# Conditional residual matmul: the DVE-transposed tile as a fixed index, matrix load order, first-batch DVE order and the final tile's two-bank product

A Trainium2 kernel in raw Bass, reviewed for correctness before it was run.

## The reference

~~~python
import numpy as np
import jax
import jax.numpy as jnp
def _softmax(x, axis=-1):
    return jax.nn.softmax(x, axis=axis)
def _gelu(x):
    return jax.nn.gelu(x, approximate=True)
def _silu(x):
    return jax.nn.silu(x)
def _sigmoid(x):
    return jax.nn.sigmoid(x)
def _layernorm(x, axis=-1, eps=1e-05):
    m = jnp.mean(x, axis=axis, keepdims=True)
    v = jnp.var(x, axis=axis, keepdims=True)
    return (x - m) / jnp.sqrt(v + eps)
def _scatter_add(tgt, idx, src, axis=0):
    return tgt.at[idx].add(src)
def _segment_sum(src, seg, n):
    return jax.ops.segment_sum(src, seg, n)
kernel_name = 'mk_cond_resid_d1_seqx_r2_a8e0ed'
def setup_inputs(seed: int=0):
    np.random.seed(seed)
    _w = jnp.asarray
    def _rec_inputs():
        import jax
        import jax.numpy as jnp
        _rk = jax.random.key(seed)
        x = -0.0001546 + 1 * jax.random.normal(jax.random.fold_in(_rk, 1), (8, 512, 512), jnp.float32)
        _lenS = 512 - jax.random.randint(jax.random.fold_in(_rk, 7), (8,), 0, max(1, 512 // 4) + 1, jnp.int32)
        _lenS2 = 512 - jax.random.randint(jax.random.fold_in(_rk, 8), (8,), 0, max(1, 512 // 4) + 1, jnp.int32)
        itok_B_1_98 = jax.random.randint(jax.random.fold_in(_rk, 11), (8,), 1, 99, jnp.int32)
        return (x, itok_B_1_98)
    x, itok_B_1_98 = _rec_inputs()
    def _L0_cond_setup():
        import jax, jax.numpy as jnp
        import numpy as np
        B = 128
        D = 512
        K = 100
        key = jax.random.key(seed)
        kx, kt, ks = jax.random.split(key, 3)
        x = jax.random.normal(kx, (B, D, D), dtype=jnp.float32)
        T = jax.random.normal(kt, (K, D, D), dtype=jnp.float32)
        fwd_steps = jax.random.randint(ks, (B,), 1, K + 1, dtype=jnp.int64)
        return {'x': x, 'fwd_steps': fwd_steps, 'T': T}
    _L0_cond_all = _L0_cond_setup()
    _L0_cond_in = {k: v for k, v in _L0_cond_all.items() if k in ('T',)}
    del _L0_cond_all
    return {'x': x, 'itok_B_1_98': itok_B_1_98, 'L0_cond_T': _L0_cond_in['T']}
def reference(x, itok_B_1_98, L0_cond_T):
    import jax
    import jax.numpy as jnp
    def _L0_cond_ref(x, fwd_steps, T):
        import jax, jax.numpy as jnp
        import numpy as np
        B = 128
        D = 512
        K = 100
        Tb = T[fwd_steps - 1]
        return jnp.einsum('bij,bjk->bik', Tb, x)
    x = x + _L0_cond_ref(x, itok_B_1_98, L0_cond_T)
    return x
_drawn_inputs = setup_inputs
def setup_inputs(seed=0):
    import zlib
    import numpy as np
    out = dict(_drawn_inputs(seed))
    spreads = {}
    factors = {}
    for name, (base, spread) in spreads.items():
        noise = np.random.default_rng([zlib.crc32(name.encode()), seed]).standard_normal(out[name].shape)
        drawn = base * np.exp(spread * noise) if base else spread * noise
        out[name] = jnp.asarray(drawn.astype(out[name].dtype))
    for name, factor in factors.items():
        out[name] = (out[name] * factor).astype(out[name].dtype)
    return out
~~~

## The kernel before

This version passed the check below.

~~~python
import concourse.bass as bass
from concourse import mybir
from contextlib import ExitStack
def cond_resid(nc, x, itok, T, out):
    fp32 = mybir.dt.float32
    fp32r = mybir.dt.float32r
    ALU = mybir.AluOpType
    COPY = mybir.ActivationFunctionType.Copy
    B, D, _ = x.shape
    K = T.shape[0]
    P = 128
    N = D // P
    S = 2
    Q = 32
    G = P // Q
    AHEAD = 2
    BY_DVE = (3,)
    BY_PE = tuple(n for n in range(N) if n not in BY_DVE)
    RUNS = sum(n - 1 not in BY_PE for n in BY_PE)
    RADIX = 4096.0
    LEAN = 1.0 - 0.5 / RADIX
    WARM, REWARM = 10, 1
    x_rows = x.rearrange("b (p n) k -> b p n k", n=N)
    out_rows = out.rearrange("b (p n) k -> b p n k", n=N)
    T_rows = T.rearrange("t (p n) j -> t p n j", n=N)
    T_cols = T.rearrange("t (m q n) (g c) -> t n g q m c", q=Q, n=N, g=G)
    itok_row = itok.rearrange("(a b) -> a b", a=1)
    ctx = ExitStack()
    with ctx:
        sb = lambda name, shape, dt: ctx.enter_context(nc.sbuf_tensor(name, shape, dt))
        ps = lambda name, shape: ctx.enter_context(nc.psum_tensor(name, shape, fp32))
        sem = lambda name: ctx.enter_context(nc.semaphore(name))
        x_sb = [sb(f"x_sb{s}", [P, N, D], fp32) for s in range(S)]
        T_sb = [sb(f"T_sb{s}", [P, len(BY_PE), D], fp32) for s in range(S)]
        T_cols_sb = [[sb(f"T_cols_sb{s}_{n}", [P, G, P], fp32) for n in BY_DVE] for s in range(S)]
        xH = [sb(f"xH{s}", [P, N, D], fp32r) for s in range(S)]
        xL = [sb(f"xL{s}", [P, N, D], fp32r) for s in range(S)]
        xD = [sb(f"xD{s}", [P, N, D], fp32r) for s in range(S)]
        TH = [sb(f"TH{n}", [P, N, P], fp32r) for n in range(N)]
        TH_r = [sb(f"TH_r{n}", [P, N, P], fp32r) for n in range(N)]
        TL = [sb(f"TL{n}", [P, N, P], fp32r) for n in range(N)]
        TD_r = [sb(f"TD_r{n}", [P, N, P], fp32r) for n in range(N)]
        rest = [sb(f"rest{i}", [P, D], fp32) for i in range(2)]
        out_sb = [sb(f"out_sb{n}", [P, D], fp32) for n in range(N)]
        eye = sb("eye", [P, P], fp32)
        turned_ps = [ps(f"turned_ps{i}", [P, N, P]) for i in range(AHEAD)]
        turned_sb = [sb(f"turned_sb{n}", [P, N, P], fp32) for n in BY_DVE]
        turned = [turned_sb[BY_DVE.index(n)] if n in BY_DVE else turned_ps[n % AHEAD] for n in range(N)]
        same = [ps(f"same{i}", [P, D]) for i in range(2)]
        diff = [ps(f"diff{i}", [P, D]) for i in range(2)]
        xH_copy = [ps(f"xH_copy{i}", [P, D]) for i in range(2)]
        eye_step = sem("eye_step")
        x_loaded = [[sem(f"x_loaded{s}_{n}") for n in range(N)] for s in range(S)]
        first_T_loaded = [sem(f"first_T_loaded{n}") for n in range(N)]
        T_loaded = [sem(f"T_loaded{s}") for s in range(S)]
        T_cols_loaded = [sem(f"T_cols_loaded{s}") for s in range(S)]
        turned_by_pe = sem("turned_by_pe")
        turned_by_dve = sem("turned_by_dve")
        TH_ready = sem("TH_ready")
        TL_ready = sem("TL_ready")
        TD_ready = sem("TD_ready")
        xH_ready = sem("xH_ready")
        xH_copied = sem("xH_copied")
        first_xL_ready = [sem(f"first_xL_ready{n}") for n in range(N)]
        xL_ready = sem("xL_ready")
        xD_ready = sem("xD_ready")
        same_ready = sem("same_ready")
        diff_ready = sem("diff_ready")
        rest_ready = sem("rest_ready")
        sum_ready = sem("sum_ready")
        stored = [sem(f"stored{n}") for n in range(N)]
        block = ctx.enter_context(nc.Block())
        def batches(eng, step):
            for s in range(S):
                step(s, s, True, False)
            with eng.Fori(1, B // S - 1) as pair:
                for s in range(S):
                    step(pair * S + s, s, False, False)
            for s in range(S):
                step(B - S + s, s, False, s == S - 1)
        def of(rows, b):
            return rows[b] if isinstance(b, int) else rows[bass.ds(b, 1)].rearrange("a p n k -> (a p) n k")
        def parts_of_tile(last, n):
            h = 2 if last and n == N - 1 else 1
            return [slice(i * D // h, (i + 1) * D // h) for i in range(h)]
        def after(ahead, b, s, n):
            k, n = divmod(n + ahead, N)
            return b + k, (s + k) % S, n
        def beyond(ahead, last, n):
            return last and n + ahead >= N
        def load_x(eng, b, s, n):
            eng.dma_start(x_sb[s][:, n], of(x_rows, b)[:, n]).then_inc(x_loaded[s][n], 16)
        @block.sync
        def _(sp):
            def matrix(b):
                t = sp.value_load(itok_row[0:1, bass.ds(b, 1)]) - 1
                t = t + (t < 0) * K
                t = t * (t > 0)
                t = t + (t > K - 1) * (K - 1 - t)
                return sp.snap(t, min_val=0, max_val=K - 1)
            def load_T_rows(t, s, i, j, done):
                sp.dma_start(T_sb[s][:, i:j], of(T_rows, t)[:, BY_PE[i]:BY_PE[i] + j - i]).then_inc(done, 16)
            def load_T_cols(t, s, n, done):
                for g in range(G):
                    sp.dma_start(T_cols_sb[s][BY_DVE.index(n)][g * Q:(g + 1) * Q],
                                 T_cols[bass.ds(t, 1), n, g].rearrange("a q m c -> (a q) m c")).then_inc(done, 16)
            def load_T(t, s):
                for i, n in enumerate(BY_PE):
                    if i == 0 or n != BY_PE[i - 1] + 1:
                        j = next((j for j in range(i + 1, len(BY_PE)) if BY_PE[j] != BY_PE[j - 1] + 1), len(BY_PE))
                        load_T_rows(t, s, i, j, T_loaded[s])
                for n in BY_DVE:
                    load_T_cols(t, s, n, T_cols_loaded[s])
            t = matrix(0)
            for n in range(N):
                if n in BY_DVE:
                    load_T_cols(t, 0, n, first_T_loaded[n])
                else:
                    load_T_rows(t, 0, BY_PE.index(n), BY_PE.index(n) + 1, first_T_loaded[n])
                if n == 0:
                    load_x(sp, 0, 0, N - 1)
            for n in range(N):
                load_x(sp, 1, 1, n)
            load_T(matrix(1), 1)
            def step(b, s, first, last):
                for n in range(N):
                    for h, k in enumerate(parts_of_tile(last, n)):
                        sp.wait_ge(sum_ready, b * N + n + 1 + h)
                        sp.dma_start(of(out_rows, b)[:, n, k], out_sb[n][:, k]).then_inc(stored[n], 16)
                    if isinstance(b, int) and b >= B - S:
                        continue
                    load_x(sp, b + S, s, n)
                    if n == 1:
                        t = matrix(b + S)
                        sp.wait_ge(turned_by_pe, (b + 1) * len(BY_PE))
                        sp.wait_ge(turned_by_dve, (b + 1) * len(BY_DVE))
                        load_T(t, s)
            batches(sp, step)
            for n in range(N):
                sp.wait_ge(stored[n], 16 * (B - 1 + len(parts_of_tile(True, n))))
        @block.scalar
        def _(act):
            def cut_x(b, s, n):
                act.wait_ge(x_loaded[s][n], (b - s) * (16 // S) + 16)
                nc.scalar.activation(xH[s][:, n], x_sb[s][:, n], COPY, scale=LEAN).then_inc(xH_ready, 1)
            def cut_T(b, n):
                if n in BY_DVE:
                    act.wait_ge(turned_by_dve, b * len(BY_DVE) + BY_DVE.index(n) + 1)
                else:
                    act.wait_ge(turned_by_pe, b * len(BY_PE) + BY_PE.index(n) + 1)
                nc.scalar.activation(TH_r[n][:], turned[n][:], COPY, scale=LEAN / RADIX)
                nc.scalar.activation(TH[n][:], turned[n][:], COPY, scale=LEAN).then_inc(TH_ready, 1)
            def copy_xH(b, s, n, bank_used):
                act.wait_ge(xH_ready, b * N + n + 1)
                if bank_used:
                    act.wait_ge(xD_ready, b * N + n - 1)
                nc.scalar.activation(xH_copy[n % 2][:], xH[s][:, n].bitcast(fp32), COPY).then_inc(xH_copied, 1)
            for n in range(N - 1):
                load_x(act, 0, 0, n)
            for n in range(N - 1):
                cut_x(0, 0, n)
            cut_T(0, 0)
            cut_x(0, 0, N - 1)
            cut_T(0, 1)
            def step(b, s, first, last):
                for n in range(N):
                    if not last:
                        if n == 0 and not (first and s == 0):
                            act.wait_ge(diff_ready, b * N)
                        cut_x(b + 1, (s + 1) % S, n)
                    if not beyond(AHEAD, last, n):
                        ahead_b, _, m = after(AHEAD, b, s, n)
                        cut_T(ahead_b, m)
                    if not last:
                        copy_xH(b + 1, (s + 1) % S, n, not (first and s == 0 and n < 2))
            batches(act, step)
        @block.gpsimd
        def _(pool):
            nc.gpsimd.memset(eye[:], 0.0).then_inc(eye_step, 1)
            pool.wait_ge(eye_step, 1)
            nc.gpsimd.affine_select(out=eye[:], in_=eye[:], compare_op=ALU.not_equal, fill=1.0,
                                    base=0, pattern=[[-1, P]], channel_multiplier=1).then_inc(eye_step, 1)
            def cut_x(b, s, n, done):
                pool.wait_ge(xH_ready, b * N + n + 1)
                nc.gpsimd.tensor_tensor(xL[s][:, n], x_sb[s][:, n], xH[s][:, n].bitcast(fp32), ALU.subtract
                                        ).then_inc(done, 1)
            def cut_T(b, n):
                pool.wait_ge(TL_ready, b * N + n + 1)
                nc.gpsimd.tensor_tensor(TD_r[n][:], TH_r[n][:].bitcast(fp32), TL[n][:].bitcast(fp32), ALU.subtract
                                        ).then_inc(TD_ready, 1)
            for n in range(0, N, 2):
                cut_x(0, 0, n, first_xL_ready[n])
            for n in range(AHEAD):
                cut_T(0, n)
            def step(b, s, first, last):
                for n in range(N):
                    if not last:
                        cut_x(b + 1, (s + 1) % S, n, xL_ready)
                    if not beyond(AHEAD, last, n):
                        ahead_b, _, m = after(AHEAD, b, s, n)
                        cut_T(ahead_b, m)
            batches(pool, step)
        @block.vector
        def _(dve):
            def first_xL(n):
                dve.wait_ge(xH_ready, n + 1)
                nc.vector.tensor_tensor(xL[0][:, n], x_sb[0][:, n], xH[0][:, n].bitcast(fp32), ALU.subtract
                                        ).then_inc(first_xL_ready[n], 1)
            def first_xD(n):
                dve.wait_ge(first_xL_ready[n], 1)
                nc.vector.scalar_tensor_tensor(xD[0][:, n], xL[0][:, n].bitcast(fp32), -RADIX,
                                               xH[0][:, n].bitcast(fp32), ALU.mult, ALU.add).then_inc(xD_ready, 1)
            def cut_x(b, s, n):
                dve.wait_ge(xL_ready, (b - 1) * N + n + 1)
                dve.wait_ge(xH_copied, (b - 1) * N + n + 1)
                nc.vector.scalar_tensor_tensor(xD[s][:, n], xL[s][:, n].bitcast(fp32), -RADIX, xH_copy[n % 2][:],
                                               ALU.mult, ALU.add).then_inc(xD_ready, 1)
            def cut_T(b, n):
                dve.wait_ge(TH_ready, b * N + n + 1)
                nc.vector.tensor_tensor(TL[n][:], turned[n][:], TH[n][:].bitcast(fp32), ALU.subtract
                                        ).then_inc(TL_ready, 1)
            def turn(b, s, n, first_T):
                if first_T:
                    dve.wait_ge(first_T_loaded[n], 16 * G)
                elif n == BY_DVE[0]:
                    dve.wait_ge(T_cols_loaded[s], (b - s) * (16 * G * len(BY_DVE) // S) + 16 * G * len(BY_DVE) * s)
                nc.vector.transpose(turned[n][:].rearrange("p j (m q) -> p m j q", q=Q),
                                    T_cols_sb[s][BY_DVE.index(n)][:].rearrange("p m (c j) -> p m j c", j=N)
                                    ).then_inc(turned_by_dve, 1)
            def sum_up(b, s, n, first, last):
                i = n % 2
                dve.wait_ge(diff_ready, b * N + n + 1)
                nc.vector.tensor_tensor(rest[i][:], x_sb[s][:, n], diff[i][:], ALU.subtract).then_inc(rest_ready, 1)
                if not (first and s == 0):
                    dve.wait_ge(stored[n], 16 * b)
                dve.wait_ge(same_ready, b * N + n + 1)
                dve.wait_ge(rest_ready, b * N + n + 1)
                for k in parts_of_tile(last, n):
                    nc.vector.scalar_tensor_tensor(out_sb[n][:, k], same[i][:, k], RADIX + 1.0, rest[i][:, k],
                                                   ALU.mult, ALU.add).then_inc(sum_ready, 1)
            first_xL(1)
            first_xD(1)
            first_xD(0)
            first_xD(2)
            cut_T(0, 0)
            first_xL(3)
            cut_T(0, 1)
            first_xD(3)
            for n in range(AHEAD + 1):
                if n in BY_DVE:
                    turn(0, 0, n, True)
            def step(b, s, first, last):
                for n in range(N):
                    if not beyond(AHEAD + 1, last, n):
                        ahead_b, ahead_s, m = after(AHEAD + 1, b, s, n)
                        if m in BY_DVE:
                            turn(ahead_b, ahead_s, m, first and s == 0 and n + AHEAD + 1 < N)
                    if not beyond(AHEAD, last, n):
                        ahead_b, _, m = after(AHEAD, b, s, n)
                        cut_T(ahead_b, m)
                    sum_first = first and s == 0 and n<=2
                    if sum_first:
                        sum_up(b, s, n, first, last)
                    if not last:
                        cut_x(b + 1, (s + 1) % S, n)
                    if not sum_first:
                        sum_up(b, s, n, first, last)
            batches(dve, step)
        @block.tensor
        def _(pe):
            def warm_up(times):
                for _ in range(times):
                    nc.tensor.matmul(diff[1][:, 0:P], eye[:], eye[:], start=True, stop=True)
            def turn(s, n):
                rows = T_sb[s][:, BY_PE.index(n)].rearrange("p (c j) -> p j c", j=N)
                for j in range(N):
                    done = nc.tensor.transpose(turned[n][:, j], rows[:, j], eye[:])
                done.then_inc(turned_by_pe, 1)
            def turn_ahead(b, s, n, first, last):
                if beyond(AHEAD, last, n):
                    return
                _, ahead_s, m = after(AHEAD, b, s, n)
                if m in BY_DVE:
                    return
                pe.wait_ge(TL_ready, b * N + n + 1)
                if first and s == 0 and n + AHEAD < N:
                    pe.wait_ge(first_T_loaded[m], 16)
                elif m == BY_PE[0]:
                    pe.wait_ge(T_loaded[ahead_s], (b + 1 - ahead_s) * (16 * RUNS // S) + 16 * RUNS * ahead_s)
                turn(ahead_s, m)
            def multiply_same(b, s, n, first):
                pe.wait_ge(TH_ready, b * N + n + 1)
                for j in range(N):
                    if n == 0:
                        pe.wait_ge(xH_ready, b * N + j + 1)
                    nc.tensor.matmul(same[n % 2][:], TH_r[n][:, j], xH[s][:, j], start=(j == 0), stop=False)
                pe.wait_ge(TL_ready, b * N + n + 1)
                for j in range(N):
                    if n == 0 and first and s == 0:
                        pe.wait_ge(first_xL_ready[j], 1)
                    elif n == 0:
                        pe.wait_ge(xL_ready, (b - 1) * N + j + 1)
                    done = nc.tensor.matmul(same[n % 2][:], TL[n][:, j], xL[s][:, j], start=False, stop=(j == N - 1))
                done.then_inc(same_ready, 1)
            def multiply_diff(b, s, n):
                pe.wait_ge(TD_ready, b * N + n + 1)
                for j in range(N):
                    if n == 0:
                        pe.wait_ge(xD_ready, b * N + j + 1)
                    done = nc.tensor.matmul(diff[n % 2][:], TD_r[n][:, j], xD[s][:, j], start=(j == 0),
                                            stop=(j == N - 1))
                done.then_inc(diff_ready, 1)
            pe.wait_ge(eye_step, 2)
            warm_up(WARM)
            for n in range(AHEAD):
                pe.wait_ge(first_T_loaded[n], 16)
                turn(0, n)
                warm_up(REWARM)
            def step(b, s, first, last):
                for n in range(N):
                    if first and s == 0 and n == 0:
                        multiply_same(b, s, n, first)
                        turn_ahead(b, s, n, first, last)
                        multiply_diff(b, s, n)
                        continue
                    turn_ahead(b, s, n, first, last)
                    if not (first and s == 0 and n < 2):
                        pe.wait_ge(sum_ready, b * N + n - 1)
                    if last and n == N - 1:
                        multiply_diff(b, s, n)
                        multiply_same(b, s, n, first)
                    else:
                        multiply_same(b, s, n, first)
                        multiply_diff(b, s, n)
            batches(pe, step)
def kernel(x, itok_B_1_98, L0_cond_T):
    import numpy as np
    import concourse.bacc as bacc
    from concourse.bass_utils import run_bass_kernel_spmd
    nc = bacc.Bacc("TRN2", target_bir_lowering=False, num_devices=1)
    arrays, args = {}, []
    for name, a in (("x", x), ("itok", itok_B_1_98), ("T", L0_cond_T)):
        arrays[name] = np.ascontiguousarray(a)
        args.append(nc.dram_tensor(name, arrays[name].shape, mybir.dt.from_np(arrays[name].dtype),
                                   kind="ExternalInput").ap())
    out = nc.dram_tensor("out", arrays["x"].shape, mybir.dt.float32, kind="ExternalOutput").ap()
    cond_resid(nc, *args, out)
    return run_bass_kernel_spmd(nc, [arrays], core_ids=[0]).results[0]["out"]
~~~

## The change

The kernel adds `T[itok-1] @ x` to `x` for eight batches, using split fp32r products, with three row tiles of T transposed on PE and the last one on DVE. The change replaces the general `BY_DVE`/`BY_PE` tuples by the single index `BY_DVE = N - 1`, and lets the row load of the next matrix start before the wait for the DVE transpose. In the first batch only tile 0 is now summed before the next batch's x is cut. The very last `same` product is computed in two column halves in two PSUM banks, so that DVE can sum and SP can store the first half while PE works on the second.

~~~diff
--- before.py
+++ after.py
@@ -13,11 +13,9 @@
     S = 2
     Q = 32
     G = P // Q
     AHEAD = 2
-    BY_DVE = (3,)
-    BY_PE = tuple(n for n in range(N) if n not in BY_DVE)
-    RUNS = sum(n - 1 not in BY_PE for n in BY_PE)
+    BY_DVE = N - 1
     RADIX = 4096.0
     LEAN = 1.0 - 0.5 / RADIX
     WARM, REWARM = 10, 1
     x_rows = x.rearrange("b (p n) k -> b p n k", n=N)
@@ -30,10 +28,10 @@
         sb = lambda name, shape, dt: ctx.enter_context(nc.sbuf_tensor(name, shape, dt))
         ps = lambda name, shape: ctx.enter_context(nc.psum_tensor(name, shape, fp32))
         sem = lambda name: ctx.enter_context(nc.semaphore(name))
         x_sb = [sb(f"x_sb{s}", [P, N, D], fp32) for s in range(S)]
-        T_sb = [sb(f"T_sb{s}", [P, len(BY_PE), D], fp32) for s in range(S)]
-        T_cols_sb = [[sb(f"T_cols_sb{s}_{n}", [P, G, P], fp32) for n in BY_DVE] for s in range(S)]
+        T_sb = [sb(f"T_sb{s}", [P, BY_DVE, D], fp32) for s in range(S)]
+        T_cols_sb = [sb(f"T_cols_sb{s}", [P, G, P], fp32) for s in range(S)]
         xH = [sb(f"xH{s}", [P, N, D], fp32r) for s in range(S)]
         xL = [sb(f"xL{s}", [P, N, D], fp32r) for s in range(S)]
         xD = [sb(f"xD{s}", [P, N, D], fp32r) for s in range(S)]
         TH = [sb(f"TH{n}", [P, N, P], fp32r) for n in range(N)]
@@ -43,10 +41,10 @@
         rest = [sb(f"rest{i}", [P, D], fp32) for i in range(2)]
         out_sb = [sb(f"out_sb{n}", [P, D], fp32) for n in range(N)]
         eye = sb("eye", [P, P], fp32)
         turned_ps = [ps(f"turned_ps{i}", [P, N, P]) for i in range(AHEAD)]
-        turned_sb = [sb(f"turned_sb{n}", [P, N, P], fp32) for n in BY_DVE]
-        turned = [turned_sb[BY_DVE.index(n)] if n in BY_DVE else turned_ps[n % AHEAD] for n in range(N)]
+        turned_sb = sb("turned_sb", [P, N, P], fp32)
+        turned = [turned_ps[n % AHEAD] for n in range(BY_DVE)] + [turned_sb]
         same = [ps(f"same{i}", [P, D]) for i in range(2)]
         diff = [ps(f"diff{i}", [P, D]) for i in range(2)]
         xH_copy = [ps(f"xH_copy{i}", [P, D]) for i in range(2)]
         eye_step = sem("eye_step")
@@ -97,32 +95,25 @@
                 t = t + (t < 0) * K
                 t = t * (t > 0)
                 t = t + (t > K - 1) * (K - 1 - t)
                 return sp.snap(t, min_val=0, max_val=K - 1)
-            def load_T_rows(t, s, i, j, done):
-                sp.dma_start(T_sb[s][:, i:j], of(T_rows, t)[:, BY_PE[i]:BY_PE[i] + j - i]).then_inc(done, 16)
-            def load_T_cols(t, s, n, done):
+            def load_T_rows(t, s, n0, n1, done):
+                sp.dma_start(T_sb[s][:, n0:n1], of(T_rows, t)[:, n0:n1]).then_inc(done, 16)
+            def load_T_cols(t, s, done):
                 for g in range(G):
-                    sp.dma_start(T_cols_sb[s][BY_DVE.index(n)][g * Q:(g + 1) * Q],
-                                 T_cols[bass.ds(t, 1), n, g].rearrange("a q m c -> (a q) m c")).then_inc(done, 16)
-            def load_T(t, s):
-                for i, n in enumerate(BY_PE):
-                    if i == 0 or n != BY_PE[i - 1] + 1:
-                        j = next((j for j in range(i + 1, len(BY_PE)) if BY_PE[j] != BY_PE[j - 1] + 1), len(BY_PE))
-                        load_T_rows(t, s, i, j, T_loaded[s])
-                for n in BY_DVE:
-                    load_T_cols(t, s, n, T_cols_loaded[s])
+                    sp.dma_start(T_cols_sb[s][g * Q:(g + 1) * Q],
+                                 T_cols[bass.ds(t, 1), BY_DVE, g].rearrange("a q m c -> (a q) m c")).then_inc(done, 16)
             t = matrix(0)
-            for n in range(N):
-                if n in BY_DVE:
-                    load_T_cols(t, 0, n, first_T_loaded[n])
-                else:
-                    load_T_rows(t, 0, BY_PE.index(n), BY_PE.index(n) + 1, first_T_loaded[n])
+            for n in range(BY_DVE):
+                load_T_rows(t, 0, n, n + 1, first_T_loaded[n])
                 if n == 0:
                     load_x(sp, 0, 0, N - 1)
+            load_T_cols(t, 0, first_T_loaded[BY_DVE])
             for n in range(N):
                 load_x(sp, 1, 1, n)
-            load_T(matrix(1), 1)
+            t = matrix(1)
+            load_T_rows(t, 1, 0, BY_DVE, T_loaded[1])
+            load_T_cols(t, 1, T_cols_loaded[1])
             def step(b, s, first, last):
                 for n in range(N):
                     for h, k in enumerate(parts_of_tile(last, n)):
                         sp.wait_ge(sum_ready, b * N + n + 1 + h)
@@ -131,11 +122,12 @@
                         continue
                     load_x(sp, b + S, s, n)
                     if n == 1:
                         t = matrix(b + S)
-                        sp.wait_ge(turned_by_pe, (b + 1) * len(BY_PE))
-                        sp.wait_ge(turned_by_dve, (b + 1) * len(BY_DVE))
-                        load_T(t, s)
+                        sp.wait_ge(turned_by_pe, (b + 1) * BY_DVE)
+                        load_T_rows(t, s, 0, BY_DVE, T_loaded[s])
+                        sp.wait_ge(turned_by_dve, b + 1)
+                        load_T_cols(t, s, T_cols_loaded[s])
             batches(sp, step)
             for n in range(N):
                 sp.wait_ge(stored[n], 16 * (B - 1 + len(parts_of_tile(True, n))))
         @block.scalar
@@ -143,12 +135,12 @@
             def cut_x(b, s, n):
                 act.wait_ge(x_loaded[s][n], (b - s) * (16 // S) + 16)
                 nc.scalar.activation(xH[s][:, n], x_sb[s][:, n], COPY, scale=LEAN).then_inc(xH_ready, 1)
             def cut_T(b, n):
-                if n in BY_DVE:
-                    act.wait_ge(turned_by_dve, b * len(BY_DVE) + BY_DVE.index(n) + 1)
+                if n == BY_DVE:
+                    act.wait_ge(turned_by_dve, b + 1)
                 else:
-                    act.wait_ge(turned_by_pe, b * len(BY_PE) + BY_PE.index(n) + 1)
+                    act.wait_ge(turned_by_pe, b * BY_DVE + n + 1)
                 nc.scalar.activation(TH_r[n][:], turned[n][:], COPY, scale=LEAN / RADIX)
                 nc.scalar.activation(TH[n][:], turned[n][:], COPY, scale=LEAN).then_inc(TH_ready, 1)
             def copy_xH(b, s, n, bank_used):
                 act.wait_ge(xH_ready, b * N + n + 1)
@@ -218,26 +210,26 @@
             def cut_T(b, n):
                 dve.wait_ge(TH_ready, b * N + n + 1)
                 nc.vector.tensor_tensor(TL[n][:], turned[n][:], TH[n][:].bitcast(fp32), ALU.subtract
                                         ).then_inc(TL_ready, 1)
-            def turn(b, s, n, first_T):
+            def turn(b, s, first_T):
                 if first_T:
-                    dve.wait_ge(first_T_loaded[n], 16 * G)
-                elif n == BY_DVE[0]:
-                    dve.wait_ge(T_cols_loaded[s], (b - s) * (16 * G * len(BY_DVE) // S) + 16 * G * len(BY_DVE) * s)
-                nc.vector.transpose(turned[n][:].rearrange("p j (m q) -> p m j q", q=Q),
-                                    T_cols_sb[s][BY_DVE.index(n)][:].rearrange("p m (c j) -> p m j c", j=N)
+                    dve.wait_ge(first_T_loaded[BY_DVE], 16 * G)
+                else:
+                    dve.wait_ge(T_cols_loaded[s], (b - s) * (16 * G // S) + 16 * G * s)
+                nc.vector.transpose(turned_sb[:].rearrange("p j (m q) -> p m j q", q=Q),
+                                    T_cols_sb[s][:].rearrange("p m (c j) -> p m j c", j=N)
                                     ).then_inc(turned_by_dve, 1)
             def sum_up(b, s, n, first, last):
                 i = n % 2
                 dve.wait_ge(diff_ready, b * N + n + 1)
                 nc.vector.tensor_tensor(rest[i][:], x_sb[s][:, n], diff[i][:], ALU.subtract).then_inc(rest_ready, 1)
                 if not (first and s == 0):
                     dve.wait_ge(stored[n], 16 * b)
-                dve.wait_ge(same_ready, b * N + n + 1)
                 dve.wait_ge(rest_ready, b * N + n + 1)
-                for k in parts_of_tile(last, n):
-                    nc.vector.scalar_tensor_tensor(out_sb[n][:, k], same[i][:, k], RADIX + 1.0, rest[i][:, k],
+                for h, k in enumerate(parts_of_tile(last, n)):
+                    dve.wait_ge(same_ready, b * N + n + 1 + h)
+                    nc.vector.scalar_tensor_tensor(out_sb[n][:, k], same[(n + h) % 2][:, k], RADIX + 1.0, rest[i][:, k],
                                                    ALU.mult, ALU.add).then_inc(sum_ready, 1)
             first_xL(1)
             first_xD(1)
             first_xD(0)
@@ -245,21 +237,16 @@
             cut_T(0, 0)
             first_xL(3)
             cut_T(0, 1)
             first_xD(3)
-            for n in range(AHEAD + 1):
-                if n in BY_DVE:
-                    turn(0, 0, n, True)
-            def step(b, s, first, last):
-                for n in range(N):
-                    if not beyond(AHEAD + 1, last, n):
-                        ahead_b, ahead_s, m = after(AHEAD + 1, b, s, n)
-                        if m in BY_DVE:
-                            turn(ahead_b, ahead_s, m, first and s == 0 and n + AHEAD + 1 < N)
+            def step(b, s, first, last):
+                for n in range(N):
+                    if n == 0:
+                        turn(b, s, first and s == 0)
                     if not beyond(AHEAD, last, n):
                         ahead_b, _, m = after(AHEAD, b, s, n)
                         cut_T(ahead_b, m)
-                    sum_first = first and s == 0 and n<=2
+                    sum_first = first and s == 0 and n == 0
                     if sum_first:
                         sum_up(b, s, n, first, last)
                     if not last:
                         cut_x(b + 1, (s + 1) % S, n)
@@ -271,23 +258,23 @@
             def warm_up(times):
                 for _ in range(times):
                     nc.tensor.matmul(diff[1][:, 0:P], eye[:], eye[:], start=True, stop=True)
             def turn(s, n):
-                rows = T_sb[s][:, BY_PE.index(n)].rearrange("p (c j) -> p j c", j=N)
+                rows = T_sb[s][:, n].rearrange("p (c j) -> p j c", j=N)
                 for j in range(N):
                     done = nc.tensor.transpose(turned[n][:, j], rows[:, j], eye[:])
                 done.then_inc(turned_by_pe, 1)
             def turn_ahead(b, s, n, first, last):
                 if beyond(AHEAD, last, n):
                     return
                 _, ahead_s, m = after(AHEAD, b, s, n)
-                if m in BY_DVE:
+                if m == BY_DVE:
                     return
                 pe.wait_ge(TL_ready, b * N + n + 1)
                 if first and s == 0 and n + AHEAD < N:
                     pe.wait_ge(first_T_loaded[m], 16)
-                elif m == BY_PE[0]:
-                    pe.wait_ge(T_loaded[ahead_s], (b + 1 - ahead_s) * (16 * RUNS // S) + 16 * RUNS * ahead_s)
+                elif m == 0:
+                    pe.wait_ge(T_loaded[ahead_s], (b + 1 - ahead_s) * (16 // S) + 16 * ahead_s)
                 turn(ahead_s, m)
             def multiply_same(b, s, n, first):
                 pe.wait_ge(TH_ready, b * N + n + 1)
                 for j in range(N):
@@ -301,8 +288,20 @@
                     elif n == 0:
                         pe.wait_ge(xL_ready, (b - 1) * N + j + 1)
                     done = nc.tensor.matmul(same[n % 2][:], TL[n][:, j], xL[s][:, j], start=False, stop=(j == N - 1))
                 done.then_inc(same_ready, 1)
+            def multiply_last_same(b, s, n):
+                for h, k in enumerate(parts_of_tile(True, n)):
+                    if h:
+                        pe.wait_ge(sum_ready, b * N + n)
+                    pe.wait_ge(TH_ready, b * N + n + 1)
+                    pe.wait_ge(TL_ready, b * N + n + 1)
+                    bank = same[(n + h) % 2]
+                    for j in range(N):
+                        nc.tensor.matmul(bank[:, k], TH_r[n][:, j], xH[s][:, j, k], start=(j == 0), stop=False)
+                    for j in range(N):
+                        done = nc.tensor.matmul(bank[:, k], TL[n][:, j], xL[s][:, j, k], start=False, stop=(j == N - 1))
+                    done.then_inc(same_ready, 1)
             def multiply_diff(b, s, n):
                 pe.wait_ge(TD_ready, b * N + n + 1)
                 for j in range(N):
                     if n == 0:
@@ -327,9 +326,9 @@
                     if not (first and s == 0 and n < 2):
                         pe.wait_ge(sum_ready, b * N + n - 1)
                     if last and n == N - 1:
                         multiply_diff(b, s, n)
-                        multiply_same(b, s, n, first)
+                        multiply_last_same(b, s, n)
                     else:
                         multiply_same(b, s, n, first)
                         multiply_diff(b, s, n)
             batches(pe, step)
~~~

## The check

The check is the build for the chip, then a run in the instruction-level simulator with its race detector on. The run must end, and the outputs must be finite and agree with the reference within bounds. The ways it can end:

A. it passes
B. a data race: two accesses to the same memory (SBUF, PSUM or DRAM) that nothing orders, a PSUM bank conflict among them
C. a semaphore race: a wait that different increments can meet, or an increment or clear that is not ordered with a wait and can change what the wait sees
D. deadlock or hang: instructions wait on each other for ever, whether the build finds the cycle, the simulator stops, or the run times out
E. NaN or inf turns up in an output or on the way
F. wrong values: finite, but they differ from the reference by more than the check allows
G. a read of memory that was never written or still holds another tile's data, or an access out of bounds
H. the build refuses the kernel: no space, an operand or instruction that the hardware rules do not allow, or a check of the builder such as low-precision accumulation
I. the chip stops the program with an error

## The review, before the run

Constants: B=8, N=4, S=2, G=4, `BY_DVE`=3.

**Final tile, the only new data path (b=7, n=3).**
- PE first passes `pe.wait_ge(sum_ready, b * N + n - 1)`, which is 30. Tile (7,1) has then been summed, so `diff[1]` and `same[1]` are free.
- Half 0 goes to `same[1][:, 0:256]`. Half 1 goes to `same[0][:, 256:512]` after `pe.wait_ge(sum_ready, b * N + n)`, which is 31. Tile (7,2), the last reader of `same[0]`, has then been summed.
- DVE reads half 0 from `same[(n + h) % 2]` = `same[1]` while PE writes `same[0]`, so the banks are distinct.
- Each half starts its own group with `start=(j == 0)` and closes it on the last TL product. Clearing the whole bank's bits harms nothing, because no other group is open in either bank.
- `same_ready` reaches 32 after half 0 and 33 after half 1. DVE waits for `b * N + n + 1 + h`, which is 32 and then 33. No other engine waits on it.
- `sum_ready` ends at 33, which matches SP's `b * N + n + 1 + h` and the final `stored[3]` wait of 16·9.
- No cycle: of PE's work, the 31st sum needs only products (7,2), which precede this code on PE. `multiply_diff` also precedes the split, so `diff_ready` 32 does not depend on the half-1 wait.
- The dropped xH and xL waits were conditional on n == 0, and PE already passed them in this batch. TH and TL waits remain.

**First-batch DVE order, the place deserving least trust.** Tiles 1 and 2 of batch 0 now run `cut_x(1, 1, n)` before `sum_up(0, n)`.
- `cut_x(1,1,1)` needs `xL_ready` 2 and `xH_copied` 2. ACT's second copy has `bank_used` false, and its preceding `cut_T(0,3)` needs only `turned_by_dve` 1, produced at n=0.
- `cut_x(1,1,2)` needs `xH_copied` 3. That copy waits for `xD_ready` 5, which is four first cuts plus `cut_x(1,1,0)`.
- ACT's earlier `cut_T(1,0)` needs `turned_by_pe` 4. PE does that turn at n=2 before its sum wait, and needs only `TL_ready` 3 and `T_loaded[1]` 16.
- PE's n=2 products wait for `sum_ready` 1, met by tile 0. Its n=3 products wait for 2, met by `sum_up(0,1)`, which precedes DVE's n=2 work.
- `cut_x(1,1,3)` follows `xD_ready` 6, from `cut_x(1,1,1)`. The chain closes, and this is the order the later batches already use.
- The buffers written early are `xD[1]`, not used before, and the alternating `xH_copy` banks, still guarded by `xD_ready`.

**DVE transpose.**
- The old look-ahead of three put the turn of tile 3 at n=0 of the same batch. `if n == 0: turn(b, s, first and s == 0)` is the same place.
- The first wait is 16·4=64 on `first_T_loaded[3]`, for four DMAs. Later waits are `(b-s)*32 + 64*s`: b=1 gives 64, b=2 gives 64, b=3 gives 128. All match.
- `turned_sb` is rewritten only after `cut_T(b-1,3)`, because DVE has since waited on `diff_ready` from PE products that waited on that TL.

**Matrix loads.**
- `T_sb[s]` is overwritten after `turned_by_pe` ≥ 3(b+1), which covers turns 0, 1 and 2 of b. `T_cols_sb[s]` is overwritten after `turned_by_dve` ≥ b+1. Splitting the two waits leaves each buffer with its own guard.
- `T_loaded` gets one 16 per load, since three contiguous rows were one DMA before too. The waits are 16 for b=1 and b=2.
- ACT's `b * BY_DVE + n + 1` equals the old 3b+n+1.
- The initial DMA order is unchanged.

**TH, TL and TD reuse.** For tile 3, ACT's `diff_ready` wait, or the `turned_by_pe` 24 wait in the last batch, precedes the overwrite. This is unchanged.

**Build.**
- No use of `RUNS`, `BY_PE` or `len(BY_DVE)` remains.
- PSUM is still eight banks, and SBUF is about 127 KiB per partition.
- Each half matmul has 256 columns inside one bank. Each DVE sum has one PSUM input.

**Numerics.** The products, constants and accumulation order are the same. All regions read are written first.

Chances: A 94%, B 2%, C 0.5%, D 1.5%, E 0.3%, F 0.7%, G 0.3%, H 0.6%, I 0.1%.

Forecast: A

## The result

The version passed the check.

## Why

The pass settles that the build accepted the kernel, the run ended, the race detector stayed quiet and the values agreed. No run with a single part removed is shown, so the reasons below come from the code. Each slip named here is not run.

**The split last product (b=7, n=3).** Half 0 uses `same[1]` and half 1 uses `same[0]`, by `bank = same[(n + h) % 2]`.
- PE enters after `pe.wait_ge(sum_ready, b * N + n - 1)`, which is 30. The sum of tile (7,1), the last reader of `same[1]` and `diff[1]`, is then done.
- Before half 1 it waits for `b * N + n`, which is 31. The sum of (7,2), the last reader of `same[0]`, is then done.
- DVE reads half 0 in one bank while PE writes half 1 in the other. Had both halves used `same[1]`, DVE's read and PE's write could have met in one bank. The Trainium skill's page "PSUM — Partial Sum Buffer" says that is a collision even at disjoint columns.
- A wait for 30 before half 1 would have let PE overwrite `same[0]` under the sum of (7,2).
- A wait for 33 there would have deadlocked. PE's wait stands before the half-1 products. DVE's half-1 sum, which makes 33, stands after its wait for `same_ready` 33, and only those products raise that.

**The counts of the split.** `done.then_inc(same_ready, 1)` runs once per half, so the semaphore goes 31, 32, 33. DVE waits for `b * N + n + 1 + h`, which is 32 and then 33. Without the `+ h`, the half-1 sum could have read `same[0]` before its products were finished. `sum_ready` also ends at 33, the value SP waits for before the second store.

**The accumulation flags.** Each half opens with `start=(j == 0)` and closes with the last TL product. No other group is open in either bank, so clearing a whole bank's written bits costs nothing.

**First-batch order on DVE.** For n=1 and n=2 of batch 0, `cut_x` now precedes `sum_up`.
- `cut_x(1,1,2)` needs the third xH copy. That copy needs `xD_ready` 5, which is four first cuts plus `cut_x(1,1,0)`.
- ACT reaches the copy after `cut_T(1,0)`, which needs `turned_by_pe` 4. PE does that turn at n=2, needing only `TL_ready` 3 and `T_loaded[1]` 16, and the `sum_ready` wait that follows it is for 1, which tile 0's sum meets, so no circle forms.
- PE's n=2 products need one sum, that of tile 0. Its n=3 products need two, and the second stands on DVE before its n=2 cut.

**One name, two meanings.** `BY_DVE = N - 1` is the index of the DVE tile and also the number of PE tiles. `b * BY_DVE + n + 1`, `(b + 1) * BY_DVE` and `range(BY_DVE)` are right only because the DVE tile is last. With `BY_DVE = 2`, no load would cover tile 3's rows and `turned` would have no entry 3.

**Matrix loads.** Each buffer keeps its own guard. `T_sb[s]` is reloaded after `turned_by_pe` reaches 3(b+1), and `T_cols_sb[s]` after `turned_by_dve` reaches b+1. The four column DMAs add 64 per load, and the waits `(b - s) * 32 + 64 * s` give 64, 64 and 128 for b=1, 2 and 3.

The evidence does not show whether the split tail or the new order saves time. SP reaches the separated T waits only after the sum of tile 1. Both turns stand earlier in the dependency chain, so splitting those waits probably changes little.

## On a chip

No chip run is shown. The bank choice in the split agrees with the collision rule on the Trainium skill's page "PSUM — Partial Sum Buffer", but whether the chip's fp32r products round as the LEAN and RADIX split needs rests on nothing shown. Timing on a chip is open as well.

## The review in hindsight

The forecast was right. The deciding step was counting the final tile with numbers: 30 and 31 for PE's two `sum_ready` waits, 32 and 33 for `same_ready`, and the check that each half has its own bank. That closed the race and the deadlock on the only new data path.

The second step that mattered was following the batch-0 chain through ACT's copy and PE's turn. No circle forms because that turn needs only `TL_ready` 3 and `T_loaded[1]` 16. The place of the turn before PE's sum wait is not what decides it, since that wait is for 1 and tile 0's sum meets it.

One gap is minor. The review checked that `b * BY_DVE + n + 1` equals the old 3b+n+1, but did not say that the equality depends on the DVE tile being last. That does not affect this version.

## What to carry to other kernels

When a tile is split in two so that one engine can start on the first half, count every semaphore the split touches at its final values, and find the last reader of each bank the halves use. Put the halves in different PSUM banks if one engine reads the first while TensorE writes the second, because disjoint columns of one bank still collide. When two steps on an engine are swapped, follow what each now waits for through every other engine until the chain ends at work that stands earlier on that engine or depends on neither step.
